# A change to a kernel

A Trainium2 kernel in raw Bass. Each change is traced through the code before it is run; then its result is given, and at the end why.

## The inputs

The reference program's inputs, by name, type and shape:

~~~text
x: float32 [64, 64, 256]
ctx_2048: float32 [64, 64, 256]
mask_BxS2_bk0: bool [64, 64]
L0_xattn_Wq: float32 [64, 64]
L0_xattn_bq: float32 [64]
L0_xattn_Wk: float32 [64, 64]
L0_xattn_bk: float32 [64]
L0_xattn_Wv: float32 [64, 64]
L0_xattn_bv: float32 [64]
L0_xattn_Wo: float32 [64, 64]
L0_xattn_bo: float32 [64]
L0_ffn_gate_w: float32 [1024, 256]
L0_ffn_gate_b: float32 [1024]
L0_ffn_val_w: float32 [1024, 256]
L0_ffn_val_b: float32 [1024]
L0_ffn_out_w: float32 [256, 1024]
L0_ffn_out_b: float32 [256]
L1_ffn_w_gate_up: float32 [2048, 256]
L1_ffn_w_proj: float32 [256, 1024]
~~~

## The kernel

This version passes the check below. Parts that the changes do not touch are left out, as marked.

~~~python
from contextlib import ExitStack
import numpy as np
import concourse.bass as bass
from concourse import mybir
F32 = mybir.dt.float32
F16 = mybir.dt.float16
BF16 = mybir.dt.bfloat16
U8 = mybir.dt.uint8
ALU = mybir.AluOpType
ACT = mybir.ActivationFunctionType
AX = mybir.AxisListType
NS, CH, T = 64, 64, 256
PAIRS = NS // 2
P = 2 * CH
HEADS, HC = 8, 8
NH = 2 * HEADS
NG = NH // 4
HID = 4 * T
NK = T // 128
MSCALE = 64.0
ROUND = 12582912.0
EPS_LN = 1e-5
EPS_RMS = float(np.finfo(np.float32).eps)
PARTS = {**{k: NH for k in ("S", "mx", "T", "E")}, "pv": NG,
         **{k: 2 for k in ("proj", "u", "Bg", "Bv", "gB", "vB", "tB", "uB", "hB", "Cg", "Cu", "th", "aC", "hC", "sq",
                           "hn", "hT", "hh", "hl", "Cd", "hr", "hq")}}
INNER = {"xnP": 1, "xnB": 1, "xnD": 1, "xnC": 1, "rsP": 1, "rsB": 1, "rsC": 1, "rsD": 1, "sxB": 1,
         "rot": 1, "sx": 1, "ms": 3, "rs": 1}
DEEP = 3
SET_POOL = 2 * DEEP + 8
ORDER = {
    "pe": """Bg0:-5 Bd:-6 proj1:1 T6:-2 T7:-2 S13:-1 Bg1:-5 pv0:-2 S14:-1 T8:-2 S15:-1 T9:-2 x3T:-7 y:-4 Bv1:-5 pv1:-2
           T10:-2 S0:0 S1:0 T11:-2 Cg0:-7 mxp:-1 Cg1:-7 T12:-2 S2:0 T13:-2 S3:0 Cu0:-7 Cu1:-7 pv2:-2 T14:-2 S4:0
           T15:-2 xcT:-6 v:1 S5:0 T0:-1 S6:0 sc:-6 pv3:-2 hT0:-7 hT1:-7 S7:0 T1:-1 T2:-1 S8:0 pT:-6 Cd0:-7 S9:0
           Cd1:-7 T3:-1 S10:0 ro:-6 proj0:2 T4:-1 S11:0 xqT:-4 hqT:-5 S12:0 T5:-1 Bv0:-4""",
    "dve": """mx11:-1 mvC:-7 mvP:2 rc:-3 vB0:-5 gB0:-5 x2:-6 mx12:-1 mx13:-1 bsD:-6 gB1:-5 mvD:-6 mx14:-1 mx15:-1 xl:-7
           x1:-4 vB1:-5 bsB:-4 mx0:0 mx1:0 hB0:-5 aC0:-7 mvB:-4 mx2:0 aC1:-7 hC0:-7 hC1:-7 mx3:0 hB1:-5 mx4:0 amH:-5
           msk:-6 mx5:0 wx:-6 sx:-5 mx6:0 amB:-4 hl0:-7 mx7:0 hl1:-7 rs:-6 mx8:0 sxB:-4 mx9:0 x4:-7 mx10:0 bsP:3
           x3:-6 r1:2 bsC:-6""",
    "act": """E4:-2 E5:-2 pc:1 E6:-2 E7:-2 tB0:-5 E8:-2 xh:-7 E9:-2 tB1:-5 E10:-2 E11:-2 th0:-7 mxc:-1 u0:-2 th1:-7
           E12:-2 E13:-2 sq0:-7 sq1:-7 E14:-2 xcTc:-6 E15:-2 E0:-1 hn0:-7 hn1:-7 u1:-2 hh0:-7 pD:-6 hh1:-7 hr0:-5
           hr1:-5 pTc:-6 E1:-1 hi:1 vst:1 xr:-4 E2:-1 xq:-4 E3:-1 xqTc:-4 hqTc:-5""",
    "pool": """rsC:-7 xnC:-7 om:-4 xb:-5 uB0:-5 r2:1 rsD:-6 xnD:-6 rsP:2 uB1:-5 xnP:2 rsB:-4 ms:-7 xnB:-4 rot:1 hq0:-5
           hq1:-5 lo:1""",
    "sp": """xP:3 st:-8 sg:-2 or:-3 cB:-5 kq:1 ov:-2 xA:-2 md:0 cP:3 d1:-2""",
}
BANKS = ("Bd pv0 Cu1 hT0 Cd0 xqT",
         "proj1 y Cg1 v hqT",
         "Bg0 Bg1 Bv1 mxp Cu0 xcT sc hT1 ro",
         "x3T Cg0 pv2 pT proj0 Bv0")
BANK = {name: bank for bank, names in enumerate(BANKS) for name in names.split()}
READER = {"proj0": "r1", "proj1": "pc", "v": "vst", "mxp": "mxc", "pv0": "u0", "pv2": "u1", "y": "x1", "xqT": "xqTc",
          "Bg0": "gB0", "Bg1": "gB1", "Bv0": "vB0", "Bv1": "vB1", "hqT": "hqTc", "Bd": "x2", "xcT": "xcTc", "sc": "msk",
          "pT": "pTc", "ro": "x3", "x3T": "xl", "Cg0": "aC0", "Cg1": "aC1", "Cu0": "hC0", "Cu1": "hC1", "hT0": "hl0",
          "hT1": "hl1", "Cd0": "x4"}
def parse(order):
    steps = []
    for word in order.split():
        name, shift = word.split(":")
        steps.append((name, kind_of(name), part_of(name), int(shift)))
    return steps
def kind_of(name):
    kind = name.rstrip("0123456789")
    return kind if kind in PARTS else name
def part_of(name):
    return int(name[len(kind_of(name)):] or 0)
STEPS = {engine: parse(order) for engine, order in ORDER.items()}
SHIFTS = {name: shift for steps in STEPS.values() for name, _, _, shift in steps}
FIRST, LAST = -max(SHIFTS.values()), PAIRS - 1 - min(SHIFTS.values())
def runs(it, shift):
    return not isinstance(it, int) or 0 <= it + shift < PAIRS
def turn_before(bank, it, name=None):
    turns = [n for n, _, _, _ in STEPS["pe"] if n in BANK and BANK[n] == bank]
    at = turns.index(name) if name else 0
    for back in range(1, 8 * len(turns)):
        before = turns[(at - back) % len(turns)]
        then = it - (back > at) * ((back - at - 1) // len(turns) + 1)
        if runs(then, SHIFTS[before]):
            reader = READER[before]
            return kind_of(reader), then + SHIFTS[before], part_of(reader)
    return None
def need(eng, sem, value):
    if isinstance(value, int) and value <= 0:
        return
    eng.wait_ge(sem, value)
START = -SHIFTS["bsP"]
LAYER0_AT, TURN_AT = START + 3, START + 3
def over_iterations(eng, body, prepare=None):
    for it in range(FIRST, LAST + 1):
        if prepare:
            prepare(it)
        body(it)
def build(nc, x, ctx, mask, w_small, biases, gate_wT, gate_b, val_wT, val_b, out_wT, out_b,
          gu_w, p_w, c_tab, c_row, out):
    with ExitStack() as stack:
        def sb(name, shape, dt=F32):
            return stack.enter_context(nc.sbuf_tensor(name, shape, dt))
        def sem(name):
            return stack.enter_context(nc.semaphore(name))
        psS = stack.enter_context(nc.psum_tensor("psS", [P, 2, 512], F32))
        psT = stack.enter_context(nc.psum_tensor("psT", [P, 2, 512], F32))
        psW = stack.enter_context(nc.psum_tensor("psW", [P, 4, 512], F32))
        tab = sb("tab", [P, 2 * T + P])
        cosT, sinT, ident = tab[:, 0:T], tab[:, T:2 * T], tab[:, 2 * T:2 * T + P]
        identb = sb("identb", [P, P], BF16)
        wsm = sb("wsm", [P, 6, P])
        wqk, wv, wo = wsm[:, 0:4, :], wsm[:, 4, :], wsm[:, 5, :]
# ... lines 108 to 122 left out
        WB = 2 * HID
# ... lines 124 to 127 left out
        gsc = sb("gsc", [P, WB // 64], BF16)
        xP, cP, xnP = sb("xP", [P, T]), sb("cP", [P, T]), sb("xnP", [P, T])
        stP, mvP, rsP = sb("stP", [P, 6]), sb("mvP", [P, 2]), sb("rsP", [P, 2])
        r1, r2, r3, rot = (sb(n, [P, 2, T]) for n in ("r1", "r2", "r3", "rot"))
        pc = sb("pc", [P, 2 * T])
        hl = sb("hl", [P, 4, T], F16)
        KQ = [sb(f"KQ{i}", [P, 2, NG, T], F16) for i in range(DEEP)]
        vst = [sb(f"vst{i}", [P, NK, NH, 32]) for i in range(DEEP)]
        mx = sb("mx", [P, 2, NK, NH])
        mxs = sb("mxs", [NH, T], F16)
# ... lines 138 to 142 left out
        rden_d = nc.dram_tensor("rden_d", (4, NG * T), F32, kind="Internal").ap()
        xA, x1 = sb("xA", [P, T]), sb("x1", [P, T])
        stB, mvB, rsB = sb("stB", [P, 6]), sb("mvB", [P, 2]), sb("rsB", [P, 2])
        xnB, xrB = sb("xnB", [P, T]), sb("xrB", [P, T])
        xqB, xqT = sb("xqB", [P, T], BF16), sb("xqT", [P, NK, P], BF16)
        sB = sb("sB", [P, 11])
        gB, vB, uB, hB = (sb(n, [P, HID]) for n in ("gB", "vB", "uB", "hB"))
        tB = stage[:, 2, HID:2 * HID]
        hrB = uB
        hqB, hqT = sb("hqB", [P, HID], BF16), sb("hqT", [P, 8, P], BF16)
        x1b, x2 = sb("x1b", [P, T]), sb("x2", [P, T])
        stD, mvD, rsD = sb("stD", [P, 6]), sb("mvD", [P, 2]), sb("rsD", [P, 2])
        xnD, cB = sb("xnD", [P, T]), sb("cB", [P, T])
        xcT = sb("xcT", [P, 4, P])
        mk8, wD = sb("mk8", [P, PAIRS, CH], U8), sb("wD", [P, CH])
        valid = sb("valid", [P, PAIRS])
# ... lines 159 to 172 left out
        S = {n: sem(n) for n in names + kinds + [f"{k}_inner" for k in INNER]}
        def after(eng, kind, pair, part=0):
            parts = PARTS.get(kind, 1)
            need(eng, S[kind], pair * parts + part + 1)
        def after_dma(eng, kind, pair, transfers=1):
            need(eng, S[kind], 16 * transfers * (pair + 1))
        def after_inner(eng, kind, pair, part, i):
            need(eng, S[f"{kind}_inner"], INNER[kind] * (pair * PARTS.get(kind, 1) + part) + i)
        def after_apart(sp, kind, pair):
            need(sp, S[kind], pair * PARTS.get(kind, 1) + PARTS.get(kind, 1))
        block = stack.enter_context(nc.Block())
# ... lines 184 to 187 left out
        def row(ap, width):
            return ap.rearrange("(o n) -> o n", o=1).broadcast_to([P, width])
        @block.sync
        def _(sp):
# ... lines 192 to 218 left out
            def body(it):
                for name, _, _, shift in STEPS["sp"]:
                    if not runs(it, shift):
                        continue
                    p = it + shift
                    if name == "xP":
                        after_apart(sp, "xnP", p - 1)
                        sp.dma_start(xP[:], x_p[p]).then_inc(S["xP"], 16)
                    elif name == "cP":
                        after_apart(sp, "v", p - 1)
                        after_apart(sp, "proj", p - 1)
                        sp.dma_start(cP[:], ctx_p[p]).then_inc(S["cP"], 16)
                    elif name == "kq":
                        after_apart(sp, "lo", p)
                        after_apart(sp, "T", p - DEEP)
                        for r, (k, q) in enumerate(((1, 2), (1, 3), (0, 2))):
                            for side, part in enumerate((k, q)):
                                sp.dma_start(KQ[p % DEEP][r::4, side, :, :], hl[:, part, :]).then_inc(S["kq"], 16)
                    elif name == "md":
                        after_apart(sp, "mxc", p)
                        sp.dma_start(KQ[p % DEEP][31::32, 1, :, :], mxs[:]).then_inc(S["md"], 16)
                    elif name == "ov":
                        after_apart(sp, "u", p)
                        after_apart(sp, "om", p - 1)
                        sp.dma_start(oV[:], uA[0::4, :, :]).then_inc(S["ov"], 16)
                    elif name == "sg":
                        after_apart(sp, "u", p)
                        after_apart(sp, "rc", p - 1)
                        sp.dma_start(den[:], uA[1::32, :, :]).then_inc(S["sg"], 16)
                    elif name == "d1":
                        after_apart(sp, "rc", p)
                        need(sp, S["or"], 64 * p)
                        sp.dma_start(rden_d.rearrange("j (b c) -> (j b) c", c=32), rden[:]).then_inc(S["d1"], 16)
                    elif name == "or":
                        need(sp, S["d1"], 16 * (p + 1))
                        after_apart(sp, "om", p - 1)
                        for j in range(4):
                            sp.dma_start(oR[32 * j:32 * j + 32, :],
                                         rden_d[j:j + 1, :].broadcast_to([HC, NG * T])).then_inc(S["or"], 16)
                    elif name == "xA":
                        after_apart(sp, "x1", p - 1)
                        sp.dma_start(xA[:], x_p[p]).then_inc(S["xA"], 16)
                    elif name == "cB":
                        after_apart(sp, "ro", p - 1)
                        sp.dma_start(cB[:], ctx_p[p]).then_inc(S["cB"], 16)
                    elif name == "st":
                        after_apart(sp, "x4", p)
                        sp.dma_start(out_p[p], x4[:, p % 2, :]).then_inc(S[("st_even", "st_odd")[p % 2]], 16)
            over_iterations(sp, body, prepare)
            sp.wait_ge(S["st_even"], 16 * PAIRS // 2)
            sp.wait_ge(S["st_odd"], 16 * PAIRS // 2)
        @block.tensor
        def _(pe):
            pe.wait_ge(S["c_in"], 16 * 2)
            pe.wait_ge(S["set_pool"], SET_POOL)
            pe.wait_ge(S["k_in"], 16 * DEEP)
            nc.tensor.matmul(psW[:, 0, 0:1], wo, bv_c, start=True, stop=True).then_inc(S["bv_ready"], 1)
            pe.wait_ge(S["set_dve"], 1)
            def bank_free(bank, it):
                before = turn_before(bank, it)
                if before is not None:
                    after(pe, *before)
            def prepare(it):
                if it == LAYER0_AT:
                    pe.wait_ge(S["ws_ready"], 3)
                    nc.tensor.matmul(psT[:, 1, 0:3], ones[:], wsum[:], start=True, stop=True)\
                        .then_inc(S["gam_ready"], 1)
                block = it - TURN_AT
                if 0 <= block < 3:
                    qw = wb[:, block, :].rearrange("p (r n) -> p r n", n=128)
                    pe.wait_ge(S["q_ready"], block + 1)
                    for half in range(2):
                        bank_free(half, it)
                        pe.wait_ge(S["qT_used"], 2 * block + half)
                        bank = psW[:, half, :].bitcast(BF16)
                        for j in range(8):
                            m = nc.tensor.transpose(bank[:, 128 * j:128 * j + 128], qw[:, 8 * half + j, :], identb[:])
                        m.then_inc(S["qT_ready"], 1)
                    pe.wait_ge(S["qT_used"], 2 * block + 2)
            def body(it):
                for name, kind, n, shift in STEPS["pe"]:
# ... lines 300 to 302 left out
                    g, r = n // 4, slice(32 * (n % 4), 32 * (n % 4) + 32)
                    if name in BANK:
                        bank = psW[:, BANK[name], :]
                        before = turn_before(BANK[name], it, name)
                        if before is not None:
                            after(pe, *before)
                    if kind == "S":
                        if n == 0:
                            after_dma(pe, "kq", p, 6)
                        after(pe, "mx", p, n - 2)
                        r = slice(32 * (n % 4), 32 * (n % 4) + 31)
                        for k in range(NK):
                            m = nc.tensor.matmul(psS[:, n % 2, T * k:T * k + T],
                                                 KQ[p % DEEP][r, 1, g, 128 * k:128 * k + 128],
                                                 KQ[p % DEEP][r, 0, g, :], start=True, stop=True)
                    elif kind == "T":
                        if n == 0:
                            after_dma(pe, "md", p)
                        if n == 1 and p == 0:
                            pe.wait_ge(S["gam_read"], 1)
                        after(pe, "E", p, n - 2)
                        for k in range(NK):
                            m = nc.tensor.matmul(psT[:, n % 2, T * k:T * k + T],
                                                 KQ[p % DEEP][r, 0, g, 128 * k:128 * k + 128],
                                                 KQ[p % DEEP][r, 1, g, :], start=True, stop=True)
                    elif kind == "mxp":
                        after(pe, "mx", p, NH - 1)
                        for k in range(NK):
                            m = nc.tensor.transpose(bank[0:NH, 128 * k:128 * k + 128], mx[:, p % 2, k, :], ident)
                    elif kind == "pv":
                        if n == 0:
                            after(pe, "vst", p)
                        after(pe, "E", p, 4 * n + 3)
                        bank = psW[:, BANK[f"pv{n // 2 * 2}"], T * (n % 2):T * (n % 2) + T]
                        for k in range(NK):
                            for j in range(4):
                                m = nc.tensor.matmul(bank[32 * j:32 * j + 32, :], vst[p % DEEP][:, k, 4 * n + j, :],
                                                     prob[:, (4 * n + j) % 8, k, :], start=(k == 0),
                                                     stop=(k == NK - 1), tile_position=(0, 32 * j))
                    elif kind == "y":
                        after(pe, "om", p)
                        m = nc.tensor.matmul(bank[:, 0:T], wo, oTA[:], start=True, stop=True)
                    elif kind == "proj":
                        if n == 0:
                            after(pe, "xnP", p)
                            after_dma(pe, "cP", p)
                        for f, j in enumerate((2 + n, n)):
                            m = nc.tensor.matmul(bank[:, T * f:T * f + T], wqk[:, j, :], (cP, xnP)[f][:],
                                                 start=True, stop=True)
                    elif kind == "v":
                        after_dma(pe, "cP", p)
                        for k in range(NK):
                            m = nc.tensor.matmul(bank[:, P * k:P * k + P], cP[:, 128 * k:128 * k + 128], wv,
                                                 start=True, stop=True)
                    elif kind == "xqT":
                        after(pe, "xq", p)
                        for k in range(NK):
                            m = nc.tensor.transpose(bank.bitcast(BF16)[:, 128 * k:128 * k + 128],
                                                    xqB[:, 128 * k:128 * k + 128], identb[:])
                    elif kind in ("Bg", "Bv"):
                        if n == 0:
                            after(pe, "xqTc", p)
                        if p == 0:
                            pe.wait_ge(S["w0_ready"], 3)
                        for k in range(NK):
                            m = nc.tensor.matmul(bank, xqT[:, k, :],
                                                 (gT if kind == "Bg" else vT)[:, k, 512 * n:512 * n + 512],
                                                 start=(k == 0), stop=(k == NK - 1))
                    elif kind == "hqT":
                        after(pe, "hq", p, 1)
                        for c in range(8):
                            m = nc.tensor.transpose(bank.bitcast(BF16)[:, 128 * c:128 * c + 128],
                                                    hqB[:, 128 * c:128 * c + 128], identb[:])
                    elif kind == "Bd":
                        after(pe, "hqTc", p)
                        for c in range(8):
                            m = nc.tensor.matmul(bank[:, 0:T], hqT[:, c, :], oT[:, c, :], start=(c == 0), stop=(c == 7))
                    elif kind == "xcT":
                        after(pe, "xnD", p)
                        after_dma(pe, "cB", p)
                        for c in range(2 * NK):
                            m = nc.tensor.transpose(bank[:, 128 * c:128 * c + 128],
                                                    (xnD, cB)[c // NK][:, 128 * (c % NK):128 * (c % NK) + 128], ident)
                    elif kind == "sc":
                        after(pe, "xcTc", p)
                        for k in range(NK):
                            m = nc.tensor.matmul(bank[:, 0:P], xcT[:, k, :], xcT[:, NK + k, :],
                                                 start=(k == 0), stop=(k == NK - 1))
                    elif kind == "pT":
                        after(pe, "pD", p)
                        m = nc.tensor.transpose(bank[:, 0:P], pD[:], ident)
                    elif kind == "ro":
                        after(pe, "pTc", p)
                        m = nc.tensor.matmul(bank[:, 0:T], pTD[:], cB[:], start=True, stop=True)
                    elif kind == "x3T":
                        after(pe, "xnC", p)
                        for k in range(NK):
                            m = nc.tensor.transpose(bank[:, 128 * k:128 * k + 128],
                                                    xnC[:, 128 * k:128 * k + 128], ident)
                    elif kind in ("Cg", "Cu"):
                        if n == 0:
                            after(pe, "xl", p)
                        w = guT[:, :, HID * (kind == "Cu") + 512 * n:HID * (kind == "Cu") + 512 * n + 512]
                        for k in range(NK):
                            for part in (xhT, xlT):
                                m = nc.tensor.matmul(bank, part[:, k, :], w[:, k, :], start=(k == 0 and part is xhT),
                                                     stop=(k == NK - 1 and part is xlT))
                    elif kind == "hT":
                        after(pe, "hn", p, n)
                        for c in range(4):
                            m = nc.tensor.transpose(bank[:, 128 * c:128 * c + 128], hnC[:, n, 128 * c:128 * c + 128],
                                                    ident)
                    elif kind == "Cd":
                        after(pe, "hl", p, n)
                        for c in range(4 * n, 4 * n + 4):
                            for part in (hhT, hlT):
                                m = nc.tensor.matmul(psW[:, BANK["Cd0"], 0:T], part[:, c, :], pT[:, c, :],
                                                     start=(c == 0 and part is hhT), stop=(c == 7 and part is hlT))
                    m.then_inc(S[kind], 1)
            over_iterations(pe, body, prepare)
        @block.scalar
        def _(act):
            act.wait_ge(S["c_in"], 16 * 2)
            def flat(t):
                return t.rearrange("p a b -> p (a b)")
            def prepare(it):
                if it == START:
                    act.wait_ge(S["w1_first"], 16)
                    nc.scalar.copy(wb[:, 0, :], stage[:, 3, :]).then_inc(S["w_cast"], 1)
                if it == START + 1:
                    act.wait_ge(S["w1_in"], 32)
                    for n in range(2):
                        nc.scalar.copy(wb[:, 1 + n, :], late[n]).then_inc(S["w_cast"], 1)
                if it == START + 2:
                    act.wait_ge(S["w0_in"], 48)
# ... lines 438 to 441 left out
                if 0 <= n < 3:
                    for half in range(2):
                        act.wait_ge(S["qT_ready"], 2 * n + half + 1)
                        bank = psW[:, half, :].bitcast(BF16)
                        if n < 2:
                            dst = guT[:, :, HID * n + 512 * half:HID * n + 512 * half + 512]\
                                .rearrange("p k (r q) -> p r k q", r=4)
                            src = bank.rearrange("p (r k q) -> p r k q", r=4, k=2)
                        else:
                            dst = pT[:, :, 128 * half:128 * half + 128]
                            src = bank.rearrange("p (k q) -> p k q", k=8)
                        nc.scalar.copy(dst, src).then_inc(S["qT_used"], 1)
            def body(it):
                for name, kind, n, shift in STEPS["act"]:
# ... lines 456 to 458 left out
                    if kind == "E":
# ... lines 460 to 462 left out
                        if n == 0 and p == 0:
                            act.wait_ge(S["w_cast"], 3)
                        m = nc.scalar.activation(flat(prob[:, n % 8, :, :]), psT[:, n % 2, :], ACT.Exp,
                                                 scale=float(HC) ** -0.5)
                    elif kind == "mxc":
                        after(act, "mxp", p)
                        after_dma(act, "md", p - 1)
                        m = nc.scalar.activation(mxs[:], psW[0:NH, BANK["mxp"], 0:T], ACT.Copy, scale=1.0 / MSCALE)
                    elif kind == "u":
                        after(act, "pv", p, 2 * n + 1)
                        after_dma(act, "ov", p - 1)
                        after_dma(act, "sg", p - 1)
                        m = nc.scalar.copy(flat(uA[:, 2 * n:2 * n + 2, :]), psW[:, BANK[f"pv{2 * n}"], :])
                    elif kind == "pc":
                        after(act, "proj", p, 1)
                        after(act, "r2", p - 1)
                        m = nc.scalar.copy(pc[:], psW[:, BANK["proj1"], :])
                    elif kind == "vst":
                        after(act, "v", p)
                        after(act, "pv", p - DEEP, NG - 1)
                        m = nc.scalar.copy(vst[p % DEEP][:, :, :, 0::4], psW[:, BANK["v"], 0:NK * P]
                                           .rearrange("p (c h d) -> p c h d", c=NK, d=HC))
                    elif kind == "hi":
                        after(act, "rot", p)
                        after_dma(act, "kq", p - 1, 6)
                        m = nc.scalar.copy(hl[:, 1:3, :], rot[:])
                    elif kind == "xr":
                        after(act, "sxB", p)
                        after(act, "xq", p - 1)
                        m = nc.scalar.activation(xrB[:], xnB[:], ACT.Copy, scale=sB[:, 3:4], bias=ROUND)
                    elif kind == "xq":
                        after(act, "xr", p)
                        after(act, "xqT", p - 1)
                        m = nc.scalar.activation(xqB[:], xrB[:], ACT.Copy, bias=-ROUND)
                    elif kind == "xqTc":
                        after(act, "xqT", p)
                        after(act, "Bg", p - 1, 1)
                        after(act, "Bv", p - 1, 1)
                        m = nc.scalar.copy(flat(xqT[:]), psW[:, BANK["xqT"], :].bitcast(BF16)[:, 0:T])
                    elif kind == "tB":
                        after(act, "gB", p, n)
                        after(act, "hB", p - 1, n)
                        m = nc.scalar.activation(tB[:, 512 * n:512 * n + 512], gB[:, 512 * n:512 * n + 512], ACT.Tanh,
                                                 scale=0.5)
                    elif kind == "hr":
                        after(act, "sx", p)
                        after(act, "hq", p - 1, n)
                        m = nc.scalar.activation(hrB[:, 512 * n:512 * n + 512], hB[:, 512 * n:512 * n + 512], ACT.Copy,
                                                 scale=sB[:, 6:7], bias=ROUND)
                    elif kind == "hqTc":
                        after(act, "hqT", p)
                        after(act, "Bd", p - 1)
                        m = nc.scalar.copy(flat(hqT[:]), psW[:, BANK["hqT"], :].bitcast(BF16))
                    elif kind == "xcTc":
                        after(act, "xcT", p)
                        after(act, "sc", p - 1)
                        m = nc.scalar.activation(flat(xcT[:]), psW[:, BANK["xcT"], :], ACT.Copy, scale=float(T) ** -0.25)
                    elif kind == "pD":
                        after(act, "wx", p)
                        after(act, "pT", p - 1)
                        after(act, "rs", p - 1)
                        for b in range(2):
                            h = slice(CH * b, CH * b + CH)
                            m = nc.scalar.activation(pD[h, h], wD[h, :], ACT.Exp, bias=sD[h, 1:2],
                                                     accum_out=sD[h, 2:3])
                    elif kind == "pTc":
                        after(act, "pT", p)
                        after(act, "ro", p - 1)
                        m = nc.scalar.copy(pTD[:], psW[:, BANK["pT"], 0:P])
                    elif kind == "xh":
                        after(act, "x3T", p)
                        after(act, "Cg", p - 1, 1)
                        after(act, "Cu", p - 1, 1)
                        m = nc.scalar.copy(flat(xhT[:]), psW[:, BANK["x3T"], 0:T])
                    elif kind == "th":
                        after(act, "Cg", p, n)
                        after(act, "aC", p - 1, n)
                        m = nc.scalar.activation(tC[:, n, :], psW[:, BANK[f"Cg{n}"], :], ACT.Tanh, scale=0.5)
                    elif kind == "sq":
                        after(act, "hC", p, n)
# ... lines 543 to 548 left out
                    elif kind == "hh":
                        after(act, "hT", p, n)
                        after(act, "Cd", p - 1, n)
                        m = nc.scalar.copy(flat(hhT[:, 4 * n:4 * n + 4, :]), psW[:, BANK[f"hT{n}"], :])
                    m.then_inc(S[kind], 1)
            over_iterations(act, body, prepare)
        @block.gpsimd
        def _(pool):
# ... lines 557 to 560 left out
            pool.wait_ge(S["tab_in"], 16)
            nc.gpsimd.tensor_copy(identb[:], ident).then_inc(S["set_pool"], 1)
            for i in range(DEEP):
                nc.gpsimd.memset(vst[i][:], 1.0).then_inc(S["set_pool"], 1)
            nc.gpsimd.memset(pD[:], 0.0).then_inc(S["set_pool"], 1)
            nc.gpsimd.memset(rnd[:], ROUND).then_inc(S["set_pool"], 1)
# ... lines 567 to 569 left out
            def body(it):
                for name, kind, n, shift in STEPS["pool"]:
# ... lines 572 to 574 left out
                    def inner(i, ins):
                        ins.then_inc(S[f"{kind}_inner"], 1)
                        after_inner(pool, kind, p, n, i)
# ... lines 578 to 581 left out
                        after(pool, ready, p)
                        inner(1, nc.gpsimd.tensor_tensor(rs[:, 0:1], mv[:, 1:2], eps[:, 0:1], ALU.add))
                        after(pool, last_use, p - 1)
                        m = nc.gpsimd.tensor_tensor(rs[:, 1:2], rs[:, 0:1], mhalf[:], ALU.pow)
                    elif kind in ("xnP", "xnB", "xnD", "xnC"):
                        dst, src, mv, rs, ready, last_use, part = {
                            "xnP": (xnP, xP, mvP, rsP, "rsP", "proj", 1), "xnB": (xnB, x1, mvB, rsB, "rsB", "xr", 0),
                            "xnD": (xnD, x2, mvD, rsD, "rsD", "xcT", 0),
                            "xnC": (xnC, x3, mvC, rsC, "rsC", "x3T", 0)}[kind]
                        centre = {"xnP": ceP, "xnB": ceB, "xnD": ceD, "xnC": ceC}[kind]
                        after(pool, ready, p)
                        inner(1, nc.gpsimd.tensor_tensor(centre[:], src[:], mv[:, 0:1].broadcast_to([P, T]),
                                                         ALU.subtract))
                        after(pool, last_use, p - 1, part)
                        m = nc.gpsimd.tensor_tensor(dst[:], centre[:], rs[:, 1:2].broadcast_to([P, T]), ALU.mult)
                    elif kind == "xb":
                        after(pool, "x1", p)
                        after(pool, "x2", p - 1)
                        m = nc.gpsimd.tensor_tensor(x1b[:], x1[:], ob_r[:], ALU.add)
                    elif kind == "r2":
                        after(pool, "pc", p)
                        after(pool, "rot", p - 1)
                        m = nc.gpsimd.tensor_tensor(r2[:], pc[:].rearrange("p (a t) -> p a t", a=2),
                                                    sinT.unsqueeze(1).broadcast_to([P, 2, T]), ALU.mult)
                    elif kind == "hq":
                        h = slice(512 * n, 512 * n + 512)
                        after(pool, "hr", p, n)
                        after(pool, "hqT", p - 1)
                        m = nc.gpsimd.tensor_tensor(hqB[:, h], hrB[:, h], rnd[:].broadcast_to([P, 512]), ALU.subtract)
                    elif kind == "rot":
                        after(pool, "r1", p)
                        after(pool, "r2", p)
                        inner(1, nc.gpsimd.tensor_tensor(r3[:], r1[:], r2[:], ALU.add))
                        after(pool, "hi", p - 1)
                        after(pool, "lo", p - 1)
                        m = nc.gpsimd.tensor_tensor(rot[:], r3[:], rope_b[:], ALU.add)
                    elif kind == "lo":
                        after(pool, "hi", p)
                        after_dma(pool, "kq", p - 1, 6)
                        m = nc.gpsimd.tensor_tensor(hl[:, 0::3, :], rot[:], hl[:, 1:3, :], ALU.subtract)
                    elif kind == "om":
                        after_dma(pool, "ov", p)
                        after_dma(pool, "or", p, 4)
                        after(pool, "y", p - 1)
                        m = nc.gpsimd.tensor_tensor(oTA[:], oV[:], oR[:], ALU.mult)
                    elif kind == "uB":
                        h = slice(512 * n, 512 * n + 512)
                        after(pool, "gB", p, n)
                        after(pool, "vB", p, n)
                        after(pool, "hq", p - 1, n)
                        m = nc.gpsimd.tensor_tensor(uB[:, h], gB[:, h], vB[:, h], ALU.mult)
                    elif kind == "ms":
                        after(pool, "sq", p, 1)
                        inner(1, nc.gpsimd.tensor_tensor(msC[:, 0:1], ssq[:, 0:1], ssq[:, 1:2], ALU.add))
                        inner(2, nc.gpsimd.tensor_tensor(msC[:, 1:2], msC[:, 0:1], eps[:, 2:3], ALU.mult))
# ... lines 637 to 642 left out
        def _(dve):
            steps = [0]
            def setup_step(ins):
                steps[0] += 1
                ins.then_inc(S["set_step"], 1)
                dve.wait_ge(S["set_step"], steps[0])
            dve.wait_ge(S["c_in"], 16 * 2)
            dve.wait_ge(S["tab_in"], 16)
            dve.wait_ge(S["bv_ready"], 1)
            nc.vector.tensor_tensor(bo_c[:], psW[:, 0, 0:1], small[:, 4:5], ALU.add).then_inc(S["set_dve"], 1)
            dve.wait_ge(S["set_dve"], 1)
            for i in range(2):
# ... lines 655 to 659 left out
            def grouped(t):
                return t.rearrange("p (g e) -> p g e", e=64)
            def each(t):
                return t[:].unsqueeze(2).broadcast_to([P, WB // 64, 64])
# ... lines 664 to 712 left out
            def body(it):
                for name, kind, n, shift in STEPS["dve"]:
# ... lines 715 to 717 left out
                    def inner(i, ins, wait=True):
                        ins.then_inc(S[f"{kind}_inner"], 1)
                        if wait:
                            after_inner(dve, kind, p, n, i)
# ... lines 722 to 728 left out
                    elif kind == "rc":
                        after_dma(dve, "sg", p)
                        need(dve, S["d1"], 16 * p)
                        m = nc.vector.reciprocal(rden[:], den[:])
                    elif kind == "x1":
                        after(dve, "y", p)
                        after_dma(dve, "xA", p)
                        after(dve, "xnB", p - 1)
                        after(dve, "xb", p - 1)
                        m = nc.vector.scalar_tensor_tensor(out=x1[:], in0=psW[:, BANK["y"], 0:T], scalar=bo_c[:, 0:1],
                                                           in1=xA[:], op0=ALU.add, op1=ALU.add)
                    elif kind in ("bsP", "bsB", "bsD", "bsC"):
                        src, st, ready = {"bsP": (xP, stP, "xP"), "bsB": (x1, stB, "x1"), "bsD": (x2, stD, "x2"),
                                          "bsC": (x3, stC, "x3")}[kind]
                        if kind == "bsP":
                            after_dma(dve, ready, p)
                        else:
                            after(dve, ready, p)
                        m = nc.vector.bn_stats(st[:], src[:])
                    elif kind in ("mvP", "mvB", "mvD", "mvC"):
                        st, mv, ready, last_use = {"mvP": (stP, mvP, "bsP", "xnP"), "mvB": (stB, mvB, "bsB", "xnB"),
                                                   "mvD": (stD, mvD, "bsD", "xnD"),
                                                   "mvC": (stC, mvC, "bsC", "xnC")}[kind]
                        after(dve, last_use, p - 1)
                        after(dve, ready, p)
                        m = nc.vector.bn_aggr(mv[:], st[:])
                    elif kind == "r1":
                        after(dve, "proj", p, 0)
                        after(dve, "rot", p - 1)
                        m = nc.vector.tensor_tensor(r1[:], psW[:, BANK["proj0"], :].rearrange("p (a t) -> p a t", a=2),
                                                    cosT.unsqueeze(1).broadcast_to([P, 2, T]), ALU.mult)
                    elif kind in ("amB", "amH"):
# ... lines 761 to 766 left out
                    elif kind == "sxB":
                        after(dve, "amB", p)
                        after(dve, "xr", p - 1)
                        inner(1, nc.vector.tensor_scalar(sB[:, 1:2], sB[:, 0:1], 1e-5, 1.0 / 127.0, ALU.max, ALU.mult))
                        nc.vector.tensor_tensor(sB[:, 8:10], gam_q[:, 0:2], sB[:, 1:2].broadcast_to([P, 2]), ALU.mult)
                        m = nc.vector.reciprocal(sB[:, 3:4], sB[:, 1:2])
                    elif kind in ("gB", "vB"):
                        h = slice(512 * n, 512 * n + 512)
                        dst, bias, of, sc, bank = {"gB": (gB, gb_r, "Bg", sB[:, 8:9], BANK[f"Bg{n}"]),
                                                   "vB": (vB, vb_r, "Bv", sB[:, 9:10], BANK[f"Bv{n}"])}[kind]
                        after(dve, of, p, n)
                        after(dve, "uB", p - 1, n)
                        if kind == "gB":
                            after(dve, "tB", p - 1, n)
                        if n == 0:
                            after(dve, "sxB", p)
                        m = nc.vector.scalar_tensor_tensor(out=dst[:, h], in0=psW[:, bank, :], scalar=sc,
                                                           in1=bias[:, h], op0=ALU.mult, op1=ALU.add)
                    elif kind == "hB":
# ... lines 786 to 791 left out
                    elif kind == "sx":
# ... lines 793 to 796 left out
                        m = nc.vector.reciprocal(sB[:, 6:7], sB[:, 5:6])
                    elif kind == "x2":
                        after(dve, "Bd", p)
                        after(dve, "sx", p)
                        after(dve, "xb", p)
                        after(dve, "x3", p - 1)
                        after(dve, "xnD", p - 1)
                        m = nc.vector.scalar_tensor_tensor(out=x2[:], in0=psW[:, BANK["Bd"], 0:T], scalar=sB[:, 10:11],
                                                           in1=x1b[:], op0=ALU.mult, op1=ALU.add)
                    elif kind == "msk":
# ... lines 807 to 823 left out
                        m = nc.vector.scalar_tensor_tensor(out=x3[:], in0=psW[:, BANK["ro"], 0:T], scalar=sD[:, 4:5],
                                                           in1=x2[:], op0=ALU.mult, op1=ALU.add)
# ... lines 826 to 859 left out
SPREAD = np.arange(P).reshape(NG, 4, HC).transpose(1, 2, 0).reshape(P)
def tables():
    c = SPREAD % HC
    half = HC // 2
    inv_freq = (np.float32(1.0) / np.float32(10000.0) ** (np.arange(0, HC, 2, dtype=np.float32) / np.float32(HC)))
    pos = np.arange(T, dtype=np.float32)[None, :] * inv_freq.astype(np.float32)[c % half][:, None]
    sign = np.where(c < half, -1.0, 1.0).astype(np.float32)[:, None]
    tab = np.concatenate([np.cos(pos), np.sin(pos) * sign, np.eye(P, dtype=np.float32)], axis=1)
    return np.ascontiguousarray(tab.astype(np.float32)), np.full((4, NG * T), -MSCALE, np.float16)
def twice(w):
    both = np.zeros((P, P), np.float32)
    both[:CH, :CH] = both[CH:, CH:] = w
    return both
def kernel(x, ctx_2048, mask_BxS2_bk0, L0_xattn_Wq, L0_xattn_bq, L0_xattn_Wk, L0_xattn_bk, L0_xattn_Wv, L0_xattn_bv,
# ... lines 874 to 882 left out
    arrays = {
# ... lines 884 to 886 left out
        "biases": np.stack([np.tile(b, 2)[SPREAD] for b in (bk, bk[turned], bq, bq[turned])]
                           + [np.tile(np.asarray(L0_xattn_bo), 2), np.tile(np.asarray(L0_xattn_bv), 2)[SPREAD]], axis=1),
# ... lines 889 to 895 left out
    for name, a in arrays.items():
        a = np.ascontiguousarray(a)
        sent[f"in_{name}"] = a
        args.append(nc.dram_tensor(f"in_{name}", a.shape, mybir.dt.from_np(a.dtype), kind="ExternalInput").ap())
    out = nc.dram_tensor("out", (NS, CH, T), F32, kind="ExternalOutput").ap()
# ... lines 901 to 903 left out
~~~

## The check

Each version is built for the chip and then run in the instruction-level simulator with its race detector on. The run must end, and the outputs must be finite and agree with the reference within bounds. A version can fail by a data race, a semaphore race, a deadlock, NaN or inf, wrong values, a read of memory that it has not written, or a refusal by the build. The simulator fills memory that was never written with NaN and refuses most reads of bytes that still belong to an earlier tile.

## Change 1, to the kernel above

~~~diff
--- before.py
+++ after.py
@@ -32,25 +32,25 @@
     "pe": """Bg0:-5 Bd:-6 proj1:1 T6:-2 T7:-2 S13:-1 Bg1:-5 pv0:-2 S14:-1 T8:-2 S15:-1 T9:-2 x3T:-7 y:-4 Bv1:-5 pv1:-2
            T10:-2 S0:0 S1:0 T11:-2 Cg0:-7 mxp:-1 Cg1:-7 T12:-2 S2:0 T13:-2 S3:0 Cu0:-7 Cu1:-7 pv2:-2 T14:-2 S4:0
            T15:-2 xcT:-6 v:1 S5:0 T0:-1 S6:0 sc:-6 pv3:-2 hT0:-7 hT1:-7 S7:0 T1:-1 T2:-1 S8:0 pT:-6 Cd0:-7 S9:0
-           Cd1:-7 T3:-1 S10:0 ro:-6 proj0:2 T4:-1 S11:0 xqT:-4 hqT:-5 S12:0 T5:-1 Bv0:-4""",
+           Cd1:-7 T3:-1 S10:0 ro:-6 proj0:2 T4:-1 S11:0 xqT:-4 S12:0 T5:-1 Bv0:-4""",
     "dve": """mx11:-1 mvC:-7 mvP:2 rc:-3 vB0:-5 gB0:-5 x2:-6 mx12:-1 mx13:-1 bsD:-6 gB1:-5 mvD:-6 mx14:-1 mx15:-1 xl:-7
            x1:-4 vB1:-5 bsB:-4 mx0:0 mx1:0 hB0:-5 aC0:-7 mvB:-4 mx2:0 aC1:-7 hC0:-7 hC1:-7 mx3:0 hB1:-5 mx4:0 amH:-5
            msk:-6 mx5:0 wx:-6 sx:-5 mx6:0 amB:-4 hl0:-7 mx7:0 hl1:-7 rs:-6 mx8:0 sxB:-4 mx9:0 x4:-7 mx10:0 bsP:3
            x3:-6 r1:2 bsC:-6""",
     "act": """E4:-2 E5:-2 pc:1 E6:-2 E7:-2 tB0:-5 E8:-2 xh:-7 E9:-2 tB1:-5 E10:-2 E11:-2 th0:-7 mxc:-1 u0:-2 th1:-7
            E12:-2 E13:-2 sq0:-7 sq1:-7 E14:-2 xcTc:-6 E15:-2 E0:-1 hn0:-7 hn1:-7 u1:-2 hh0:-7 pD:-6 hh1:-7 hr0:-5
-           hr1:-5 pTc:-6 E1:-1 hi:1 vst:1 xr:-4 E2:-1 xq:-4 E3:-1 xqTc:-4 hqTc:-5""",
+           hr1:-5 pTc:-6 E1:-1 hi:1 vst:1 xr:-4 E2:-1 xq:-4 E3:-1 xqTc:-4""",
     "pool": """rsC:-7 xnC:-7 om:-4 xb:-5 uB0:-5 r2:1 rsD:-6 xnD:-6 rsP:2 uB1:-5 xnP:2 rsB:-4 ms:-7 xnB:-4 rot:1 hq0:-5
            hq1:-5 lo:1""",
-    "sp": """xP:3 st:-8 sg:-2 or:-3 cB:-5 kq:1 ov:-2 xA:-2 md:0 cP:3 d1:-2""",
+    "sp": """xP:3 st:-8 sg:-2 or:-3 cB:-5 kq:1 ov:-2 xA:-2 md:0 cP:3 d1:-2 ht:-4""",
 }
 BANKS = ("Bd pv0 Cu1 hT0 Cd0 xqT",
-         "proj1 y Cg1 v hqT",
+         "proj1 y Cg1 v",
          "Bg0 Bg1 Bv1 mxp Cu0 xcT sc hT1 ro",
          "x3T Cg0 pv2 pT proj0 Bv0")
 BANK = {name: bank for bank, names in enumerate(BANKS) for name in names.split()}
 READER = {"proj0": "r1", "proj1": "pc", "v": "vst", "mxp": "mxc", "pv0": "u0", "pv2": "u1", "y": "x1", "xqT": "xqTc",
-          "Bg0": "gB0", "Bg1": "gB1", "Bv0": "vB0", "Bv1": "vB1", "hqT": "hqTc", "Bd": "x2", "xcT": "xcTc", "sc": "msk",
+          "Bg0": "gB0", "Bg1": "gB1", "Bv0": "vB0", "Bv1": "vB1", "Bd": "x2", "xcT": "xcTc", "sc": "msk",
           "pT": "pTc", "ro": "x3", "x3T": "xl", "Cg0": "aC0", "Cg1": "aC1", "Cu0": "hC0", "Cu1": "hC1", "hT0": "hl0",
           "hT1": "hl1", "Cd0": "x4"}
 def parse(order):
@@ -255,6 +255,11 @@
                         for j in range(4):
                             sp.dma_start(oR[32 * j:32 * j + 32, :],
                                          rden_d[j:j + 1, :].broadcast_to([HC, NG * T])).then_inc(S["or"], 16)
+                    elif name == "ht":
+                        after_apart(sp, "hq", p)
+                        after_apart(sp, "Bd", p - 1)
+                        for c in range(8):
+                            sp.dma_start_transpose(out=hqT[:, c, :], in_=hqB[:, 128 * c:128 * c + 128]).then_inc(S["ht"], 16)
                     elif name == "xA":
                         after_apart(sp, "x1", p - 1)
                         sp.dma_start(xA[:], x_p[p]).then_inc(S["xA"], 16)
@@ -368,13 +373,8 @@
                             m = nc.tensor.matmul(bank, xqT[:, k, :],
                                                  (gT if kind == "Bg" else vT)[:, k, 512 * n:512 * n + 512],
                                                  start=(k == 0), stop=(k == NK - 1))
-                    elif kind == "hqT":
-                        after(pe, "hq", p, 1)
-                        for c in range(8):
-                            m = nc.tensor.transpose(bank.bitcast(BF16)[:, 128 * c:128 * c + 128],
-                                                    hqB[:, 128 * c:128 * c + 128], identb[:])
                     elif kind == "Bd":
-                        after(pe, "hqTc", p)
+                        after_dma(pe, "ht", p, 8)
                         for c in range(8):
                             m = nc.tensor.matmul(bank[:, 0:T], hqT[:, c, :], oT[:, c, :], start=(c == 0), stop=(c == 7))
                     elif kind == "xcT":
@@ -509,10 +509,6 @@
                         after(act, "hq", p - 1, n)
                         m = nc.scalar.activation(hrB[:, 512 * n:512 * n + 512], hB[:, 512 * n:512 * n + 512], ACT.Copy,
                                                  scale=sB[:, 6:7], bias=ROUND)
-                    elif kind == "hqTc":
-                        after(act, "hqT", p)
-                        after(act, "Bd", p - 1)
-                        m = nc.scalar.copy(flat(hqT[:]), psW[:, BANK["hqT"], :].bitcast(BF16))
                     elif kind == "xcTc":
                         after(act, "xcT", p)
                         after(act, "sc", p - 1)
@@ -606,7 +602,7 @@
                     elif kind == "hq":
                         h = slice(512 * n, 512 * n + 512)
                         after(pool, "hr", p, n)
-                        after(pool, "hqT", p - 1)
+                        after_dma(pool, "ht", p - 1, 8)
                         m = nc.gpsimd.tensor_tensor(hqB[:, h], hrB[:, h], rnd[:].broadcast_to([P, 512]), ALU.subtract)
                     elif kind == "rot":
                         after(pool, "r1", p)
~~~

### Trace

1. The hunks, in order.
 - `ORDER`: drops `hqT:-5` from pe and `hqTc:-5` from act, appends `ht:-4` to sp. `BANKS`: bank 1 becomes `proj1 y Cg1 v`. `READER`: loses `"hqT": "hqTc"`.
 - sync body: new branch `ht`, eight transposing DMAs from `hqB` to `hqT`, semaphore `S["ht"]`.
 - tensor body: removes the eight PE transposes; `Bd` waits `after_dma(pe, "ht", p, 8)` instead of `hqTc`.
 - scalar body: removes the copy from PSUM to `hqT`, with its waits on `hqT` p and `Bd` p-1.
 - pool body: `hq` waits on `ht` p-1 with 8 transfers instead of on `hqT` p-1.

2. Names. `parse` gives `ht` the kind `ht`, since the string has no digits, and `PARTS` holds `hT`, not `ht`, so the two do not mix. `S = {n: sem(n) for n in names + kinds + ...}` is printed, but the definitions of `names` and `kinds` are in the left-out part of the build. Whether `ht` enters through `STEPS` cannot be read here, so no verdict rests on it. In the printed lines no use of `S["hqT"]` or `S["hqTc"]` remains.

3. Semaphore arithmetic. Each of the eight transfers does `.then_inc(S["ht"], 16)`, so a pair adds 128. `after_dma(pe, "ht", p, 8)` waits 16 * 8 * (p+1): 128 for p = 0, 2048 for p = 15, 4096 for p = 31. Pool for pair p waits 128 * p, which is the full count of pair p-1.
 Could pair p's early increments fill in for pair p-1's? The DMAs of pair p are issued after `after_apart(sp, "Bd", p - 1)`, and `Bd` p-1 itself waited for 128 * p. By then all eight transfers of pair p-1 have arrived. The Trainium skill (DMA: Bandwidth & Descriptors) warns of exactly that sharing of a semaphore between DMAs in flight; here every wait names the whole set of eight, so no partial count is used.

4. Source `hqB`. Written by `hq0` and `hq1`, columns 0–511 and 512–1023. `after_apart(sp, "hq", p)` needs 2p + 2, since `PARTS["hq"]` is 2: 2 at p = 0, 32 at p = 15, 64 at p = 31. Both halves are therefore complete before the first transfer. The overwrite of `hqB` by `hq` of pair p waits for 128 * p on `ht`, after all reads of pair p-1. The write-after-read closes on that pool line.

5. Destination `hqT`. Eight disjoint slices `hqT[:, c, :]`, c = 0..7, cover all 1024 columns. The reader `Bd` waits for the full count. The overwrite for pair p needs `Bd` >= p, that is `Bd` of pair p-1 complete; the increment sits on the last of its eight matmuls, and matmuls finish in program order. At p = 0 both the `Bd` wait and the pool's `ht` wait have value 0 and `need` returns. Nothing unordered is left on this buffer.

6. Legality and meaning of the transfer. The input is `hqB[:, 128c:128c+128]`, 128 × 128 bf16 in SBUF; the output is 128 × 128 bf16 in SBUF, at 256 * c bytes into the tensor. The skill page on DMA asks for HWDGE (SP qualifies), an SBUF destination, a 2-byte dtype, partitions in multiples of 16 and 32-byte alignment; the slice offsets keep the alignment if the base does. The result `out[j, i] = in[i, j]` equals the old PE transpose, `hqT[:, c, :] = hqB block c transposed`, so `Bd` contracts the same rows with `oT[:, c, :]`. Only SP issues transposes in the printed code, so the silent corruption between two transposing streams does not arise here. The values are integers of quantised bf16, moved without a cast.

7. Is `ht:-4` one trip too early? At iteration it, `ht` handles pair it-4, while pool's `hq` of that pair runs at pool iteration it+1. SP is a queue in order, so it stalls at the end of iteration it until pool reaches `hq1` of iteration it+1. The question is whether that `hq1` needs any DMA from SP iteration it+1.
 Take it = 10, pair 6.
 - Pool iteration 11 before `hq1`: `om` pair 7 needs `ov` 7 (SP 9) and `or` 7 (SP 10, before `ht`). `rsP` pair 13 needs `xP` 13 (SP 10, first step) through `bsP` at dve 10. `r2` pair 12 needs `proj1` 12, hence `cP` 12 (SP 9). `rot` 12 needs `hi` 11 and `lo` 11, whose `kq` 10 is SP 9.
 - `hr` 6 is act iteration 11. Before it: `u0` and `u1` pair 9 need `ov` 8 and `sg` 8, both SP 10. `mxc` 10 needs `md` 9, SP 9. `E0` 10 needs `T0` 10, which needs `md` 10: SP 10, ahead of `ht` and waiting on `mxc` 10, which comes before `E0` in act.
 - PE iteration 11: `S0` 11 needs `kq` 11, SP 10. `xcT` 5 needs `cB` 5, SP 10. `v` 12 needs `cP` 12. `Bd` 5 needs `ht` 5, SP 9.
 - DVE iteration 11 up to `sx`: `rc` 8 needs `sg` 8 (SP 10) and `d1` through pair 7 (SP 9). `x1` 7 needs `xA` 7, SP 9.
 Nothing there comes from SP 11.

8. The SP steps just before `ht` at iteration 10: `cP` 13 waits for `v` 12 at PE 11, `d1` 8 waits for `rc` 8 at dve 11. They already trail by the same trip, so `ht` adds a later point of the same trip. After `ht` 6, `st`, `sg` and the others of SP 11 follow. First trip: pair 0 at it = 4, `hq` at pool 5, `Bd` at PE 6. Last: pair 31 at it = 35, `hq` at pool 36, `Bd` at PE 37; `LAST` is 39. No cycle appears in the printed lines. Parts of the DVE and ACT bodies are left out and could hold further waits; they are not guessed at.

9. Bank 1 without `hqT`. The PE order of its turns is `proj1:1, y:-4, Cg1:-7, v:1`. For `proj1` at it = 10, `back = 1` gives `v` at it 9, pair 10, reader `vst`; PE waits for `vst` 10, after the last reader of the bank. `v` follows `Cg1`, whose reader is `aC1`. At it = 0 to 2 `bank_free(1, it)` gives `v` at it-1, pairs 0, 1 and 2, so the weight transposes also wait for `vst`. At it = 38, `Cg1` pair 31 goes back past turns that do not run to `Cg1` pair 30. Every conflict in the bank is still covered.

10. Waits lost with the removed blocks. `hqTc` gave PE knowledge of act progress one trip earlier; `Bg0`, immediately before `Bd`, waits for `xqTc`, the step just ahead of the old `hqTc`. `Bd`'s own bank 0 turn waits for the reader of `xqT`, again `xqTc`. Act's wait on `Bd` p-1 guarded only the write of `hqT`, now made by SP. The chain `Bd` ← `ht` ← `hq` ← `hr` keeps what `x2` relied on. `uB` and `hrB` share memory and are guarded by `hq` p-1 directly, in both `uB` and `hr`.

11. Weighing. No fault is certain in the printed lines. Remaining doubts are the unseen semaphore list, which could stop the build, and the builder's own rules for the SBUF-to-SBUF transposing DMA. The riskiest new access is the DMA write of `hqT` against `Bd`'s read of the previous pair, closed by `after_apart(sp, "Bd", p - 1)`; the riskiest order is `ht:-4`, which step 7 leaves without a cycle. The forecast is that the version passes.

Verdict before the run: it passes the check (chance of passing: 70 in 100).

### Result

The version passed the check.

## Why change 1 passed

A near version deadlocked:

~~~text
DeadlockException: Deadlock detected!
simulate(): machine quiescent with 41 timeline(s) still parked — deadlock:
  core 0 I-10164: parked on SemWait { wait: SyncWait { sync_type: semaphore, id: 139, ant_name: Some("proj"), wait_mode: sem_ge_imm, wait_value: Some(16), wait_reg: None }, receive_overhead_ns: 4 }
  core 0 I-13819: parked on SemWait { wait: SyncWait { sync_type: semaphore, id: 147, ant_name: Some("x2"), wait_mode: sem_ge_imm, wait_value: Some(1), wait_reg: None }, receive_overhead_ns: 35 }
[cut]
~~~

From that version to this one:

~~~diff
--- before.py
+++ after.py
@@ -43,5 +43,5 @@
     "pool": """rsC:-7 xnC:-7 om:-4 xb:-5 uB0:-5 r2:1 rsD:-6 xnD:-6 rsP:2 uB1:-5 xnP:2 rsB:-4 ms:-7 xnB:-4 rot:1 hq0:-5
            hq1:-5 lo:1""",
-    "sp": """xP:3 st:-8 sg:-2 or:-3 cB:-5 kq:1 ov:-2 xA:-2 ht:-5 md:0 cP:3 d1:-2""",
+    "sp": """xP:3 st:-8 sg:-2 or:-3 cB:-5 kq:1 ov:-2 xA:-2 md:0 cP:3 d1:-2 ht:-4""",
 }
 BANKS = ("Bd pv0 Cu1 hT0 Cd0 xqT",
~~~

It could most easily have broken in the in-order SP queue, whose waits run ahead of the transposes. `xA` for pair p waits on `x1` of pair p-1, and the vector engine reaches that only after an `x2`. That `x2` waits on `Bd`, which now waits on `ht`.

The printed code gives the near version's cycle with `xA:-2 ht:-5`. In SP iteration 5, `xA` of pair 3 waits for `x1` of pair 2. In vector iteration 6, `x2:-6` (pair 0) stands before `x1:-4` (pair 2). `x2` needs `Bd` of pair 0, whose `after_dma(pe, "ht", p, 8)` needs `ht` of pair 0, and that stands behind `xA` on SP.

The message fits. I-13819's `x2` >= 1 is likely Pool's `xb` of pair 1. I-10164's `proj` >= 16 (2*7+2) is likely `pc` of pair 7, because `proj1` of pair 7 follows `Bd` of pair 0 in PE iteration 6. The message names neither instruction.

With `d1:-2 ht:-4`, `ht` of pair 0 is issued in SP iteration 4, before `xA` of pair 3. It waits for `hq` of pair 0 in Pool iteration 5, and no `Bd` runs in PE iteration 5. The rule comes from the code: SP's steps are issued in `ORDER`, so a transfer must precede every SP wait that depends on it.

The trace in hindsight. The forecast was right. Step 7 decided it: "`Bd` 5 needs `ht` 5, SP 9" is the link that opens the cycle in the passing order. The account stays partial. Step 8 names the waits of `cP` 13 and `d1` 8 but leaves out `xA` 8, which in SP 10 waits for `x1` 7 in vector iteration 11, behind `x2` 5. That was the wait closing the near version's cycle.

Steps 2 and 8 leave unseen parts open. The result settles that `S["ht"]` exists, that the build accepts the SBUF-to-SBUF transpose, and that no left-out wait deadlocks under the simulator. A chip run is not run.

To carry over. When a step moves from PE and ACT to the in-order SP queue, check every SP wait ahead of it, here `xA` on `x1`, for a path back through the new step's consumer, using the iteration each engine reaches it.
